# A change to a kernel

A Trainium2 kernel in raw Bass. Each change is traced through the code before it is run; then its result is given, and at the end why.

## The inputs

The reference program's inputs, by name, type and shape:

~~~text
x: float32 [16, 96, 96, 96]
L0_conv_w_mask: float32 [512, 96]
L0_conv_w_i1: float32 [288, 105]
L0_conv_b_i1: float32 [288]
L0_conv_w_i2: float32 [96, 288]
L0_conv_b_i2: float32 [96]
L0_conv_w_l1: float32 [144, 96]
L0_conv_b_l1: float32 [144]
L0_conv_w_l2: float32 [288, 144]
L0_conv_b_l2: float32 [288]
L0_conv_w_conv: float32 [96, 32]
L0_ffn_W1: float32 [384, 96]
L0_ffn_b1: float32 [384]
L0_ffn_W2: float32 [96, 384]
L0_ffn_b2: float32 [96]
~~~

## The kernel

This version passes the check below. Parts that the changes do not touch are left out, as marked.

~~~python
from contextlib import ExitStack
import concourse.bass as bass
from concourse import mybir
ALU = mybir.AluOpType
ACT = mybir.ActivationFunctionType
AX_X = mybir.AxisListType.X
F32 = mybir.dt.float32
F32R = mybir.dt.float32r
F16 = mybir.dt.float16
F8 = mybir.dt.float8e5
I32 = mybir.dt.int32
U32 = mybir.dt.uint32
P = 128
C = 96
J = 9
V = 512
NH = 3
H1 = 144
HA = 112
HB = H1 - HA
CC = 32
HID = 384
JC = J * C
JP = J * P
JM = JC + J + 1
HALF = [(0, 5), (5, 9)]
GROUPS = [(0, 2), (2, 4), (4, 6), (6, 8), (8, 9)]
NG = len(GROUPS)
NC = 9
TOK = JP // 3
LOAD, SPLIT, MATCH, SELECT, PICK, MIX, INPUT, HIDDEN, CONV, NORM, FFN, FFN2, STORE = range(13)
RING = 8
UNROLL = 8
LEAD = 16
def build(nc, x_cm, x_pm, w_mask, w_i1t, b_i1, w_i2t, b_i2, w_l1t, b_l1, w_l2, b_l2, w_convt,
# ... lines 36 to 40 left out
    with ExitStack() as ctx:
        def sb(name, shape, dt=F32):
            return ctx.enter_context(nc.sbuf_tensor(name, shape, dt))
        def sem(name):
            return ctx.enter_context(nc.semaphore(name))
        proto_rows = nc.dram_tensor("proto_rows", [V, 2 * C], F32, kind="Internal").ap()
        y_ps = [ctx.enter_context(nc.psum_tensor(f"y_ps{b}", [P, 2, 512], F32)) for b in range(2)]
        bank = [ctx.enter_context(nc.psum_tensor(f"bank{b}", [P, 512], F32)) for b in range(4)]
# ... lines 49 to 51 left out
        iota_j = sb("iota_j", [P, J])
        row_base = sb("row_base", [P, 1])
# ... lines 54 to 77 left out
        f1_b = sb("f1_b", [P, NH])
# ... lines 79 to 83 left out
        f2_b = sb("f2_b", [P, J, C], F16)
# ... lines 85 to 94 left out
        best_y = [sb(f"best_y{b}", [P, J]) for b in range(2)]
        stats = [sb(f"stats{b}", [P, J, 6]) for b in range(2)]
        m_dif = sb("m_dif", [P, J])
        m_sq = sb("m_sq", [P, J])
        m_two = sb("m_two", [P, J])
        mean2_x = [sb(f"mean2_x{b}", [P, J]) for b in range(RING)]
        mean_t = [sb(f"mean_t{b}", [P, J]) for b in range(2)]
        sq_t = sb("sq_t", [P, J])
        sq_junk = sb("sq_junk", [P, JC])
        va = sb("va", [P, 3 * J])
        ra = [sb(f"ra{b}", [P, 3 * J]) for b in range(RING)]
        r_t = sb("r_t", [P, 3 * J])
        r_u = sb("r_u", [P, 3 * J])
        r_v = sb("r_v", [P, 3 * J])
        r1 = sb("r1", [P, 3 * J])
        cosj = sb("cosj", [P, J])
        top = [sb(f"top{b}", [P, 8]) for b in range(4)]
        top_j = sb("top_j", [P, 8], U32)
        one_j = sb("one_j", [P, J])
        junk_mean = sb("junk_mean", [P, J])
        junk_rstd = sb("junk_rstd", [P, J])
        x_index = [sb(f"x_index{b}", [P, 1], U32) for b in range(2)]
        sel_mean = [sb(f"sel_mean{b}", [P, 1]) for b in range(2)]
        sel_rstd = [sb(f"sel_rstd{b}", [P, 1]) for b in range(2)]
        xsel = [sb(f"xsel{b}", [P, C]) for b in range(2)]
        xn = [sb(f"xn{b}", [P, C]) for b in range(4)]
        xnt = sb("xnt", [C, P])
        top_v = sb("top_v", [P, 8])
        w_index = [sb(f"w_index{b}", [P, 8], U32) for b in range(2)]
        wsel = [sb(f"wsel{b}", [P, 2 * C]) for b in range(2)]
        prod = sb("prod", [P, JC])
        t_dev = [sb(f"t_dev{b}", [P, JC]) for b in range(2)]
        simraw = sb("simraw", [P, J])
        rest = [sb(f"rest{b}", [P, 1]) for b in range(2)]
        wterm = sb("wterm", [P, C])
        mix_in = [sb(f"mix_in{b}", [P, C + J + 1]) for b in range(2)]
        mix_t = sb("mix_t", [C + J + 1, P])
        hid = sb("hid", [C, NH * P])
        vcs = sb("vcs", [C + 1, P])
        h1f = sb("h1f", [HA + 1, 2, P])
        h1h = sb("h1h", [HA + 1, 2, P], F32R)
        h1l = sb("h1l", [HA + 1, P], F32R)
# ... lines 137 to 144 stand in the diff
        o_pm = [sb(f"o_pm{b}", [P, JC]) for b in range(2)]
        s_mask = sem("prototypes_loaded")
        s_setup = sem("setup_loaded")
# ... lines 148 to 154 left out
        s_xp = [sem(f"xp_loaded{b}") for b in range(RING)]
        s_xh = sem("xh_ready")
        s_xl = sem("xl_ready")
        s_y = sem("y_filled")
        s_yd = sem("y_drained")
        s_dve = sem("dve_step")
        s_xi = sem("x_index_ready")
        s_xg = [sem(f"xsel_gathered{b}") for b in range(2)]
        s_xn = sem("xn_ready")
        s_xnf = sem("xnt_filled")
        s_xnt = sem("xnt_ready")
        s_ys = sem("ysel_filled")
        s_wi = sem("w_index_ready")
        s_wg = [sem(f"wsel_gathered{b}") for b in range(2)]
        s_pr = sem("prod_ready")
        s_prd = sem("prod_used")
        s_mi = sem("mix_in_ready")
# ... lines 172 to 178 left out
        s_h1h = sem("h1h_ready")
        s_h1l = sem("h1l_ready")
        s_h1s = sem("h1h_low_part_ready")
# ... lines 182 to 184 left out
        s_sq = sem("sq_t_ready")
        s_va = sem("sq_t_used")
        s_rest = sem("rest_ready")
        s_wt = sem("wterm_ready")
        s_rt = sem("root_ready")
# ... lines 190 to 194 left out
        s_y16 = sem("y16_ready")
        s_h16 = sem("h16_ready")
        s_h8 = sem("h8_ready")
        s_f2 = sem("ffn2_filled")
        s_z = sem("z16_ready")
        s_zb = sem("zb_ready")
        s_o = sem("out_ready")
        s_os = [sem(f"out_stored{b}") for b in range(2)]
        block = ctx.enter_context(nc.Block())
        class Run:
            def __init__(self, eng):
                self.eng, self.ahead = eng, None
            def live(self, s, stage):
                return self.ahead is not None or 0 <= s - stage < NT
            def wait(self, sem, value, per_slot=1):
                if self.ahead is not None:
                    assert value > 0
                    self.eng.wait_ge(sem, self.ahead * int(per_slot * UNROLL) + value)
                elif value > 0:
                    self.eng.wait_ge(sem, value)
            def landed(self, sems, t):
                n = len(sems)
                self.wait(sems[t % n], 16 * (t // n + 1), 16 / n)
            def apart(self):
                self.eng.sem_inc(s_apart, 1)
# ... lines 220 to 231 left out
                for s in range(NT, SLOTS):
                    body(s)
        class Steps:
# ... lines 235 to 246 stand in the diff
        N_SETUP = 22
        POOL_A = 5
        POOL0 = 13
# ... lines 250 to 252 left out
        def _(sp):
# ... lines 254 to 262 left out
            for i in range(3):
                sp.dma_start(l1_w[0:C, 1, HB * i:HB * (i + 1)], w_l1t[:, HA:]).then_inc(s_setup, 16)
                sp.dma_start(l1_w[C:C + 1, 1, HB * i:HB * (i + 1)], b_l1[:, HA:]).then_inc(s_setup, 16)
# ... lines 266 to 268 left out
            def slot(s):
                if run.live(s, LOAD):
                    t = s
                    run.wait(s_xh, t - 1)
                    run.wait(s_xl, t - 1)
                    sp.dma_start(xc[t % 2][:], x_cm[run.tile(t)]).then_inc(s_xc[t % 2], 16)
                if run.live(s, SPLIT):
                    t = s - SPLIT
                    run.wait(s_t, 2 * (t - RING + 1), 2)
                    sp.dma_start(xp[t % RING][:], x_pm[run.tile(t)]).then_inc(s_xp[t % RING], 16)
                if run.live(s, STORE):
                    t = s - STORE
                    run.wait(s_o, t + 1)
                    sp.dma_start(out[run.tile(t)], o_pm[t % 2][:]).then_inc(s_os[t % 2], 16)
# ... lines 283 to 287 left out
        def _(pool):
            done = [0]
            def step(ins):
                ins.then_inc(s_pool0, 1)
                done[0] += 1
                pool.wait_ge(s_pool0, done[0])
# ... lines 294 to 299 left out
            assert done[0] == POOL_A
            step(pool.iota(iota_i[:, 0:J], pattern=[[1, J]], base=0, channel_multiplier=0))
            step(pool.iota(iota_i[:, J:J + 1], pattern=[[0, 1]], base=0, channel_multiplier=J))
            for b in range(2):
                step(pool.memset(mix_in[b][:, C + J:], 1.0))
                step(pool.memset(tq[b][:], 0.0))
            step(pool.memset(va[:], 1.0))
            step(pool.memset(vcs[C:C + 1, :], 1.0))
# ... lines 308 to 314 stand in the diff
                    run.wait(s_xn, t - 1)
                    run.apart()
# ... lines 317 to 324 stand in the diff
                    run.wait(s_tf, 2 * (t - 1), 2)
                    run.apart()
                    pool.tensor_tensor(
                        tq[t % 2][:].bitcast(F8).rearrange("p (j c b) -> p j c b", j=J, b=2)[:, :, :, 1],
# ... lines 329 to 334 stand in the diff
                    run.wait(s_t, 2 * (t + 1), 2)
                    run.wait(s_tq, t - 1)
                    pool.tensor_tensor(
# ... lines 338 to 343 stand in the diff
                    run.wait(s_prd, t)
                    pool.tensor_tensor(
                        prod[:].rearrange("p (j c) -> p j c", c=C),
# ... lines 347 to 358 stand in the diff
                    run.wait(s_xh, t + 1)
# ... lines 360 to 370 stand in the diff
                    run.wait(s_mi, t - 1)
                    run.wait(s_pr, t - 1)
                    run.apart()
# ... lines 374 to 379 stand in the diff
            run = Run(act)
            for dst, src in [
                (l2_w[:, :, 0:HA], w_l2.rearrange("(c j) k -> c j k", j=J)[:, :, 0:HA]),
                *[(l2_w[:, :, HA + 1 + HB * i:HA + 1 + HB * (i + 1)],
                   w_l2.rearrange("(c j) k -> c j k", j=J)[:, :, HA:]) for i in range(3)],
                (l2_b[:], b_l2), (conv_w[:], w_convt),
                (f1_f[:], w_1t), (f1_bf[:], b_1), (f2_f[:], w_2t.rearrange("(q k) n -> k q n", q=NH)),
# ... lines 387 to 389 left out
            for n in range(4):
                k, (j0, j1) = n // 2, HALF[n % 2]
                rows = HA + 1 if k == 0 else 3 * HB
                act.wait_ge(s_pe0, 5 + n)
                act.wait_ge(s_pool0, POOL_A)
                act.copy(comb[0:rows, k, j0 * C:j1 * C], bank[n][0:rows, 0:(j1 - j0) * C]).then_inc(s_comb, 1)
            def ffn1_out(s, k):
                if run.live(s, FFN):
# ... lines 398 to 413 stand in the diff
                    j0, j1 = HALF[n]
                    run.wait(s_f2, 2 * t + n + 1, 2)
                    run.wait(s_zb, t)
                    act.copy(z16[:, j0 * C:j1 * C], bank[2 - n][:, 0:(j1 - j0) * C]).then_inc(s_z, 1)
            def turned(s, n):
                if run.live(s, NORM):
                    t = s - NORM
                    j0, j1 = HALF[n]
                    run.wait(s_tf, 2 * t + n + 1, 2)
                    run.wait(s_f1, NC * (t - 1), NC)
                    act.copy(tqt[t % 2][:, j0 * P:j1 * P], bank16[3 - n][0:C, 0:(j1 - j0) * P]).then_inc(s_tt, 1)
            def squares(s, js):
                if run.live(s, CONV):
                    t = s - CONV
                    for j in js:
                        if j == 0:
                            run.wait(s_dev, t + 1)
                            run.wait(s_va, t)
                            run.apart()
                        ins = act.activation(sq_junk[:, j * C:(j + 1) * C], t_dev[t % 2][:, j * C:(j + 1) * C],
                                             ACT.Square, accum_out=sq_t[:, j:j + 1])
                    if js[-1] == J - 1:
                        ins.then_inc(s_sq, 1)
            def vcs_out(s):
                if run.live(s, HIDDEN):
# ... lines 439 to 441 left out
                    act.activation(vcs[0:C, :], bank[1][0:C, 0:P], ACT.Tanh, bias=i2_b[:, 0:1]).then_inc(s_vcs, 1)
            def xnt_out(s):
                if run.live(s, PICK):
                    t = s - PICK
                    run.wait(s_xnf, t + 1)
                    run.wait(s_ys, t)
                    act.copy(xnt[:], bank[1][0:C, 0:P]).then_inc(s_xnt, 1)
            def mix_out(s):
                if run.live(s, INPUT):
                    t = s - INPUT
                    run.wait(s_mf, t + 1)
                    run.wait(s_i2, t)
                    act.copy(mix_t[:], bank[1][0:C + J + 1, 0:P]).then_inc(s_mt, 1)
            def high(s):
                if run.live(s, SPLIT):
                    t = s - SPLIT
                    run.landed(s_xc, t)
                    run.wait(s_y, NG * (t - 1), NG)
                    act.copy(xh[t % 2][:], xc[t % 2][:]).then_inc(s_xh, 1)
            def layer1_out(s):
                if run.live(s, HIDDEN):
# ... lines 463 to 465 left out
                    run.wait(s_h1s, t)
# ... lines 467 to 469 left out
                    act.activation(h1h[:], l1, ACT.Relu).then_inc(s_h1h, 1)
            def weighted(s):
                if run.live(s, MIX):
                    t = s - MIX
                    run.landed(s_wg, t)
                    run.wait(s_rest, t + 1)
                    run.wait(s_mi, t)
                    act.activation(wterm[:], wsel[t % 2][:, 0:C], ACT.Copy, scale=rest[t % 2][:, 0:1]).then_inc(s_wt, 1)
            def hidden1_out(s):
                if run.live(s, INPUT):
                    t = s - INPUT
                    run.wait(s_i1, t + 1)
                    run.wait(s_i2, t)
# ... lines 483 to 514 stand in the diff
            run = Run(pe)
            pe.wait_ge(s_dve0, 1)
            pe.wait_ge(s_pool0, POOL_A)
            for q in range(4):
                pe.transpose(bank[q][0:C, 0:P], proto[:, q, C:2 * C], ident[:]).then_inc(s_pe0, 1)
            pe.wait_ge(s_setup, 16 * N_SETUP)
            pe.wait_ge(s_dve0, 7)
            for n in range(4):
                k, (j0, j1) = n // 2, HALF[n % 2]
                for j in range(j0, j1):
                    w = l2_w[:, j, 0:HA + 1] if k == 0 else l2_w[:, j, HA + 1:]
                    rows = HA + 1 if k == 0 else 3 * HB
# ... lines 527 to 542 left out
            def claim(b, sem, value, per_slot=1):
# ... lines 544 to 546 left out
                reader[b] = [sem, value, per_slot]
# ... lines 548 to 550 left out
            def match(s, j):
# ... lines 552 to 566 left out
            def turn(s, n):
                if run.live(s, NORM):
                    t = s - NORM
                    j0, j1 = HALF[n]
# ... lines 571 to 576 left out
            def ffn1(s, k):
                if run.live(s, FFN):
                    t = s - FFN
                    q, r = k // 3, k % 3
                    claim(0, s_y16, NC * t + k + 1, NC)
                    if k == 0:
                        run.wait(s_tt, 2 * (t + 1), 2)
                    pe.matmul(bank[0][:, 0:TOK], f1_w[:, q * P:(q + 1) * P],
                              tqt[t % 2][:, r * TOK:(r + 1) * TOK], start=True, stop=True).then_inc(s_f1, 1)
            def ffn2(s, n):
                if run.live(s, FFN2):
                    t = s - FFN2
                    j0, j1 = HALF[n]
                    claim(2 - n, s_z, 2 * t + n + 1, 2)
                    run.wait(s_h8, NH * (t + 1), NH)
                    run.apart()
                    for j in range(j0, j1):
                        for q in range(NH):
                            last = pe.matmul(bank[2 - n][:, (j - j0) * C:(j - j0 + 1) * C],
                                             h8[t % 2][:, q, j * P:(j + 1) * P], f2_w[:, q, :],
                                             start=(q == 0), stop=(q == NH - 1))
                    last.then_inc(s_f2, 1)
            def conv(s, n):
                if run.live(s, CONV):
                    t = s - CONV
                    j0, j1 = HALF[n]
                    claim(2 + n, *((s_t, 2 * t + 1, 2) if n == 0 else (s_mean, t + 1, 1)))
                    run.wait(s_h1l, t + 1)
                    run.wait(s_h1s, t + 1)
                    c0, c1 = (0, j1 * C) if n == 0 else (j0 * C, JM)
                    for m, (a, w) in enumerate([
                            (h1h[:, 0, :], comb_hi[:, 0, c0:c1]), (h1h[:, 0, :], comb_lo[:, c0:c1]),
                            (h1l[:], comb_hi[:, 0, c0:c1]),
                            (h1h[0:3 * HB, 1, :], comb_hi[0:3 * HB, 1, c0:c1])]):
                        last = pe.matmul(bank[2 + n][:, 0:c1 - c0], a, w, start=(m == 0), stop=(m == 3))
                    last.then_inc(s_cv, 1)
# ... lines 613 to 631 left out
            def turn_x(s):
                if run.live(s, PICK):
                    t = s - PICK
                    claim(1, s_xnt, t + 1)
                    run.wait(s_xn, t + 1)
                    pe.transpose(bank[1][0:C, 0:P], xn[t % 4][:], ident[:]).then_inc(s_xnf, 1)
            def pick(s):
                if run.live(s, PICK):
# ... lines 640 to 642 left out
                    pe.matmul(bank[3][:], xnt[:], proto_t[:], start=True, stop=True).then_inc(s_ys, 1)
            def turn_mix(s):
                if run.live(s, INPUT):
                    t = s - INPUT
                    claim(1, s_mt, t + 1)
                    run.wait(s_mi, t + 1)
                    pe.transpose(bank[1][0:C + J + 1, 0:P], mix_in[t % 2][:], ident[:]).then_inc(s_mf, 1)
            def hidden1(s):
                if run.live(s, INPUT):
                    t = s - INPUT
                    claim(1, s_hid, t + 1)
                    run.wait(s_mt, t + 1)
                    for q in range(NH):
                        last = pe.matmul(bank[1][0:C, q * P:(q + 1) * P], i1_w[:, q * C:(q + 1) * C], mix_t[:],
                                         start=True, stop=True)
                    last.then_inc(s_i1, 1)
            def slot(s):
                match(s, 0)
                ffn1(s, 0)
# ... lines 662 to 675 stand in the diff
                ffn1(s, 4)
# ... lines 677 to 690 stand in the diff
        @block.vector
        def _(dve):
            run = Run(dve)
            def rsqrt_seed(va, ra, u):
                yield dve.tensor_scalar(u.bitcast(I32), va.bitcast(I32), 1, None, ALU.logical_shift_right)
                yield dve.tensor_scalar(ra.bitcast(I32), u.bitcast(I32), -1.0, float(0x5F3759DF),
                                        ALU.mult, ALU.add)
            def newton(va, ra, u, w):
                yield dve.tensor_tensor(u, ra, ra, ALU.mult)
                yield dve.scalar_tensor_tensor(w, u, -0.5, va, ALU.mult, ALU.mult)
                yield dve.scalar_tensor_tensor(ra, w, 1.5, ra, ALU.add, ALU.mult)
            once = [0]
            def step(ins):
                ins.then_inc(s_dve, 1)
                once[0] += 1
                dve.wait_ge(s_dve, once[0])
# ... lines 707 to 722 left out
            for q in range(4):
                dve.wait_ge(s_pe0, 1 + q)
                dve.tensor_copy(proto_t[:].rearrange("c (p q) -> c p q", q=4)[:, :, q],
                                bank[q][0:C, 0:P]).then_inc(s_dve0, 1)
            dve.wait_ge(s_dve0, 5)
            step(dve.tensor_copy(proto_hi[:], proto_t[:]))
            dve.tensor_tensor(proto_lo[:], proto_t[:], proto_hi[:].bitcast(F32), ALU.subtract).then_inc(s_dve0, 1)
# ... lines 730 to 746 left out
            dve.tensor_scalar(lin_w[:], bank[1][0:C + J + 1, 0:C], 0.2, None, ALU.mult).then_inc(s_dve0, 1)
            dve.wait_ge(s_comb, 4)
            step(dve.tensor_reduce(comb_sum[:], comb[:, :, 0:JC].rearrange("k h (j c) -> k h j c", c=C), AX_X, ALU.add))
            step(dve.tensor_scalar(comb[:, :, JC:JC + J], comb_sum[:], 1.0 / C, None, ALU.mult))
            step(dve.tensor_copy(comb_hi[:], comb[:]))
            dve.tensor_tensor(comb_lo[:], comb[:, 0, :], comb_hi[:, 0, :].bitcast(F32), ALU.subtract)
            dve.tensor_tensor(comb_hi[2 * HB:3 * HB, 1, :], comb[2 * HB:3 * HB, 1, :],
                              comb_hi[2 * HB:3 * HB, 1, :].bitcast(F32), ALU.subtract).then_inc(s_dve0, 1)
            dve.wait_ge(s_pool0, POOL0)
            dve.tensor_copy(ident16[:], ident[:]).then_inc(s_dve0, 1)
            step(dve.tensor_copy(iota_j[:], iota_i[:, 0:J]))
# ... lines 758 to 771 stand in the diff
                    for j in js:
                        if j == 0:
# ... lines 774 to 785 stand in the diff
                    t = s - CONV
                    j0, j1 = HALF[n]
# ... lines 788 to 931 stand in the diff
def kernel(x, L0_conv_w_mask, L0_conv_w_i1, L0_conv_b_i1, L0_conv_w_i2, L0_conv_b_i2, L0_conv_w_l1,
           L0_conv_b_l1, L0_conv_w_l2, L0_conv_b_l2, L0_conv_w_conv, L0_ffn_W1, L0_ffn_b1, L0_ffn_W2,
           L0_ffn_b2):
# ... lines 935 to 962 left out
~~~

## The check

Each version is built for the chip and then run in the instruction-level simulator with its race detector on. The run must end, and the outputs must be finite and agree with the reference within bounds. A version can fail by a data race, a semaphore race, a deadlock, NaN or inf, wrong values, a read of memory that it has not written, or a refusal by the build. The simulator fills memory that was never written with NaN and refuses most reads of bytes that still belong to an earlier tile.

## Change 1, to the kernel above

~~~diff
--- before.py
+++ after.py
@@ -137,8 +137,8 @@
         t_pm = [sb(f"t_pm{b}", [P, JC]) for b in range(RING)]
         tq = [sb(f"tq{b}", [P, JC], F16) for b in range(2)]
         tqt = [sb(f"tqt{b}", [C, JP], F16) for b in range(2)]
-        y16 = sb("y16", [P, NH, 3, TOK + 8], F16)
-        h16 = sb("h16", [P, NH, J, P + 8], F16)
+        y16 = [sb(f"y16{b}", [P, NH, JP], F16) for b in range(2)]
+        h16 = sb("h16", [P, NH, JP], F16)
         h8 = [sb(f"h8{b}", [P, NH, JP], F8) for b in range(2)]
         z16 = sb("z16", [P, JC], F16)
         zb = sb("zb", [P, JC], F16)
@@ -235,12 +235,12 @@
             def __init__(self, run, per_slot):
                 self.run, self.per_slot, self.n = run, per_slot, 0
                 self.kept = {}
-            def done(self, ins):
+            def done(self, name, ins):
                 ins.then_inc(s_dve, 1)
                 self.n += 1
-                return self.n
-            def need(self, n):
-                self.run.wait(s_dve, n, self.per_slot)
+                self.kept[name] = self.n
+            def need(self, name):
+                self.run.wait(s_dve, self.kept[name], self.per_slot)
             def skip(self, slots):
                 self.n += slots * self.per_slot
                 self.kept = {k: n + slots * self.per_slot for k, n in self.kept.items()}
@@ -308,7 +308,7 @@
             assert done[0] == POOL0
             pool.wait_ge(s_tab, 16)
             run = Run(pool)
-            def slot(s):
+            def gather_x(s):
                 if run.live(s, SELECT):
                     t = s - SELECT
                     run.wait(s_xi, t + 1)
@@ -317,8 +317,10 @@
                     pool.indirect_dma_start(
                         out=xsel[t % 2][:], out_offset=None, in_=x_rows,
                         in_offset=bass.IndirectOffsetOnAxis(ap=x_index[t % 2][:, 0:1], axis=0)).then_inc(s_xg[t % 2], 16)
+            def lock(s):
                 if run.live(s, MATCH) or run.live(s, NORM):
                     run.wait(s_rt, s - MATCH + 1)
+            def t_norm(s):
                 if run.live(s, NORM):
                     t = s - NORM
                     run.wait(s_dev, t + 1)
@@ -329,6 +331,7 @@
                         t_dev[t % 2][:].rearrange("p (j c) -> p j c", c=C),
                         ra[(s - MATCH) % RING][:, 2 * J:3 * J].unsqueeze(2).to_broadcast([P, J, C]), ALU.mult,
                         saturate=False).then_inc(s_tq, 1)
+            def t_center(s):
                 if run.live(s, CONV):
                     t = s - CONV
                     run.wait(s_mean, t + 1)
@@ -338,6 +341,7 @@
                         t_dev[t % 2][:].rearrange("p (j c) -> p j c", c=C),
                         t_pm[t % RING][:].rearrange("p (j c) -> p j c", c=C),
                         mean_t[t % 2][:].unsqueeze(2).to_broadcast([P, J, C]), ALU.subtract).then_inc(s_dev, 1)
+            def product(s):
                 if run.live(s, MIX):
                     t = s - MIX
                     run.landed(s_wg, t)
@@ -347,12 +351,14 @@
                         xp[t % RING][:].rearrange("p (j c) -> p j c", c=C),
                         wsel[t % 2][:, C:2 * C].unsqueeze(1).to_broadcast([P, J, C]),
                         ALU.mult).then_inc(s_pr, 1)
+            def output(s):
                 if run.live(s, STORE):
                     t = s - STORE
                     run.wait(s_zb, t + 1)
                     run.wait(s_t, 2 * (t + 1), 2)
                     run.landed(s_os, t - 2)
                     pool.tensor_tensor(o_pm[t % 2][:], t_pm[t % RING][:], zb[:], ALU.add).then_inc(s_o, 1)
+            def low_x(s):
                 if run.live(s, SPLIT):
                     t = s - SPLIT
                     run.landed(s_xc, t)
@@ -360,11 +366,13 @@
                     run.wait(s_y, NG * (t - 1), NG)
                     pool.tensor_tensor(xl[t % 2][:], xc[t % 2][:], xh[t % 2][:].bitcast(F32),
                                        ALU.subtract).then_inc(s_xl, 1)
+            def low_h(s):
                 if run.live(s, HIDDEN):
                     t = s - HIDDEN
                     run.wait(s_h1h, t + 1)
                     run.wait(s_cv, 2 * t, 2)
                     pool.tensor_tensor(h1l[:], h1f[:, 0, :], h1h[:, 0, :].bitcast(F32), ALU.subtract).then_inc(s_h1l, 1)
+            def gather_w(s):
                 if run.live(s, PICK):
                     t = s - PICK
                     run.wait(s_wi, t + 1)
@@ -374,6 +382,16 @@
                     pool.indirect_dma_start(
                         out=wsel[t % 2][:], out_offset=None, in_=proto_rows,
                         in_offset=bass.IndirectOffsetOnAxis(ap=w_index[t % 2][:, 0:1], axis=0)).then_inc(s_wg[t % 2], 16)
+            def slot(s):
+                lock(s)
+                gather_x(s)
+                t_norm(s)
+                t_center(s)
+                output(s)
+                product(s)
+                low_x(s)
+                low_h(s)
+                gather_w(s)
             run.slots(slot)
         @block.scalar
         def _(act):
@@ -398,16 +416,15 @@
                     t = s - FFN
                     q, r = k // 3, k % 3
                     run.wait(s_f1, NC * t + k + 1, NC)
-                    run.wait(s_h16, NH * (t - 1) + q + 1, NH)
-                    act.copy(y16[:, q, r, 0:TOK], bank[0][:, 0:TOK]).then_inc(s_y16, 1)
-            def hidden8(s, stage, q):
-                if run.live(s, stage):
-                    t = s - stage
+                    run.wait(s_h16, NH * (t - 2) + q + 1, NH)
+                    act.copy(y16[t % 2][:, q, r * TOK:(r + 1) * TOK], bank[0][:, 0:TOK]).then_inc(s_y16, 1)
+            def hidden8(s, q):
+                if run.live(s, FFN2):
+                    t = s - FFN2
                     run.wait(s_h16, NH * t + q + 1, NH)
                     run.wait(s_f2, 2 * (t - 1), 2)
                     run.apart()
-                    act.activation(h8[t % 2][:, q, :].rearrange("p (j l) -> p j l", l=P), h16[:, q, :, 0:P], ACT.Copy,
-                                   saturate=False).then_inc(s_h8, 1)
+                    act.activation(h8[t % 2][:, q, :], h16[:, q, :], ACT.Copy, saturate=False).then_inc(s_h8, 1)
             def ffn2_out(s, n):
                 if run.live(s, FFN2):
                     t = s - FFN2
@@ -483,32 +500,31 @@
                     act.activation(hid[:], bank[1][0:C, 0:NH * P], ACT.Relu).then_inc(s_hid, 1)
             def slot(s):
                 ffn1_out(s, 0)
-                hidden8(s, FFN2, 1)
                 vcs_out(s)
                 high(s)
+                xnt_out(s)
                 ffn1_out(s, 1)
-                xnt_out(s)
+                hidden8(s, 0)
+                mix_out(s)
                 ffn1_out(s, 2)
-                mix_out(s)
                 layer1_out(s)
-                hidden8(s, FFN2, 2)
                 ffn1_out(s, 3)
+                hidden8(s, 1)
+                ffn1_out(s, 4)
+                turned(s, 0)
+                hidden8(s, 2)
+                turned(s, 1)
+                weighted(s)
+                ffn1_out(s, 5)
+                ffn2_out(s, 0)
+                ffn1_out(s, 6)
                 hidden1_out(s)
-                weighted(s)
-                ffn1_out(s, 4)
-                squares(s, range(0, 2))
-                turned(s, 0)
-                ffn1_out(s, 5)
-                turned(s, 1)
-                squares(s, range(2, 3))
-                hidden8(s, FFN, 0)
-                ffn1_out(s, 6)
-                squares(s, range(3, 5))
-                ffn2_out(s, 0)
+                squares(s, range(0, 3))
+                ffn2_out(s, 1)
+                squares(s, range(3, 6))
                 ffn1_out(s, 7)
-                squares(s, range(5, 9))
-                ffn2_out(s, 1)
                 ffn1_out(s, 8)
+                squares(s, range(6, 9))
             run.slots(slot)
         @block.tensor
         def _(pe):
@@ -662,14 +678,14 @@
                 hidden2(s)
                 conv(s, 0)
                 match(s, 1)
+                conv(s, 1)
+                turn_x(s)
                 ffn1(s, 1)
-                turn_x(s)
-                conv(s, 1)
                 match(s, 2)
+                turn_mix(s)
                 ffn1(s, 2)
-                turn_mix(s)
+                match(s, 3)
                 layer1(s)
-                match(s, 3)
                 ffn1(s, 3)
                 hidden1(s)
                 match(s, 4)
@@ -677,14 +693,14 @@
                 turn(s, 0)
                 match(s, 5)
                 ffn1(s, 5)
+                match(s, 6)
                 turn(s, 1)
                 pick(s)
-                match(s, 6)
+                ffn2(s, 0)
                 ffn1(s, 6)
-                ffn2(s, 0)
                 match(s, 7)
+                ffn2(s, 1)
                 ffn1(s, 7)
-                ffn2(s, 1)
                 match(s, 8)
                 ffn1(s, 8)
             run.slots(slot, skip)
@@ -758,14 +774,144 @@
             step(dve.tensor_copy(row_base[:], iota_i[:, J:J + 1]))
             steps = Steps(run, STEPS)
             steps.n = once[0]
-            steps.kept["base"] = once[0]
-            def best_of_512(s, g):
-                t = s - MATCH
-                n = NG * t + g
-                j0, j1 = GROUPS[g]
-                run.wait(s_y, n + 1, NG)
-                return dve.tensor_reduce(best_y[t % 2][:, j0:j1], y_ps[n % 2][:, 0:j1 - j0, :], AX_X,
-                                         ALU.max).then_inc(s_yd, 1)
+            def cos(s):
+                if run.live(s, SELECT):
+                    t = s - SELECT
+                    run.wait(s_rt, t + 1)
+                    run.wait(s_yd, NG * (t + 1), NG)
+                    steps.done("cos", dve.tensor_tensor(cosj[:], best_y[t % 2][:], ra[t % RING][:, 0:J], ALU.mult))
+            def best_cos(s):
+                if run.live(s, SELECT):
+                    t = s - SELECT
+                    steps.need("cos")
+                    run.apart()
+                    steps.done("top", dve.max(top[t % 4][:], cosj[:]))
+            def best_j(s):
+                if run.live(s, SELECT):
+                    t = s - SELECT
+                    steps.need("top")
+                    run.apart()
+                    steps.done("top_j", dve.max_index(top_j[:], top[t % 4][:], cosj[:]))
+            def index(s):
+                if run.live(s, SELECT):
+                    t = s - SELECT
+                    steps.need("top_j")
+                    dve.tensor_tensor(x_index[t % 2][:], top_j[:, 0:1], row_base[:], ALU.add).then_inc(s_xi, 1)
+            def one_hot(s):
+                if run.live(s, SELECT):
+                    steps.need("top_j")
+                    steps.done("one", dve.tensor_scalar(one_j[:], iota_j[:], top_j[:, 0:1], None, ALU.is_equal))
+            def pick_mean(s):
+                if run.live(s, SELECT):
+                    t = s - SELECT
+                    steps.need("one")
+                    dve.tensor_tensor_reduce(junk_mean[:], one_j[:], mean2_x[t % RING][:], 0.5, 0.0, ALU.mult, ALU.add,
+                                             sel_mean[t % 2][:])
+            def pick_root(s):
+                if run.live(s, SELECT):
+                    t = s - SELECT
+                    steps.done("sel", dve.tensor_tensor_reduce(
+                        junk_rstd[:], one_j[:], ra[t % RING][:, J:2 * J], 1.0, 0.0, ALU.mult, ALU.add, sel_rstd[t % 2][:]))
+            def next_rows(s):
+                if run.live(s, SELECT):
+                    steps.done("rows", dve.tensor_scalar(row_base[:], row_base[:], float(JP), None, ALU.add))
+            def low_part(s):
+                if run.live(s, CONV):
+                    run.wait(s_h1h, s - CONV + 1)
+                    dve.tensor_tensor(h1h[0:HB, 1, :], h1f[0:HB, 1, :], h1h[0:HB, 1, :].bitcast(F32),
+                                      ALU.subtract).then_inc(s_h1s, 1)
+            def x_dif(s):
+                if run.live(s, MATCH):
+                    st = stats[(s - MATCH) % 2]
+                    steps.need("x")
+                    steps.done("dif", dve.tensor_tensor(m_dif[:], st[:, :, 1], st[:, :, 4], ALU.subtract))
+            def x_two(s):
+                if run.live(s, MATCH):
+                    st = stats[(s - MATCH) % 2]
+                    steps.done("two", dve.tensor_tensor(m_two[:], st[:, :, 2], st[:, :, 5], ALU.add))
+            def x_mean(s):
+                if run.live(s, MATCH):
+                    t = s - MATCH
+                    st = stats[t % 2]
+                    steps.done("mean", dve.tensor_tensor(mean2_x[t % RING][:], st[:, :, 1], st[:, :, 4], ALU.add))
+            def x_sq(s):
+                if run.live(s, MATCH):
+                    steps.need("dif")
+                    steps.done("sq", dve.scalar_tensor_tensor(m_sq[:], m_dif[:], C / 4.0, m_dif[:], ALU.mult, ALU.mult))
+            def x_norm(s):
+                if run.live(s, MATCH):
+                    steps.need("sq")
+                    steps.done("norm", dve.tensor_tensor(va[:, 0:J], m_two[:], m_sq[:], ALU.add))
+            def x_var(s):
+                if run.live(s, MATCH):
+                    steps.need("norm")
+                    steps.done("va", dve.tensor_scalar(va[:, J:2 * J], va[:, 0:J], 1.0 / C, 1e-6, ALU.mult, ALU.add))
+            def t_var(s):
+                if run.live(s, NORM):
+                    run.wait(s_sq, s - NORM + 1)
+                    dve.tensor_scalar(va[:, 2 * J:], sq_t[:], 1.0 / C, 1e-5, ALU.mult, ALU.add).then_inc(s_va, 1)
+            def mix_sims(s):
+                if run.live(s, INPUT):
+                    t = s - INPUT
+                    steps.need("sim")
+                    dve.tensor_tensor(mix_in[t % 2][:, C:C + J], simraw[:], ra[t % RING][:, 0:J],
+                                      ALU.mult).then_inc(s_prd, 1)
+            def mix_row(s):
+                if run.live(s, INPUT):
+                    t = s - INPUT
+                    run.wait(s_wt, t + 1)
+                    dve.scalar_tensor_tensor(mix_in[t % 2][:, 0:C], xn[t % 4][:], top[t % 4][:, 0:1], wterm[:],
+                                             ALU.mult, ALU.add).then_inc(s_mi, 1)
+            def remainder(s):
+                if run.live(s, MIX):
+                    t = s - MIX
+                    dve.tensor_scalar(rest[t % 2][:], top[t % 4][:, 0:1], -1.0, 1.0, ALU.mult, ALU.add).then_inc(s_rest, 1)
+            def normed_x(s):
+                if run.live(s, PICK):
+                    t = s - PICK
+                    run.landed(s_xg, t)
+                    steps.need("sel")
+                    dve.tensor_scalar(xn[t % 4][:], xsel[t % 2][:], sel_mean[t % 2][:, 0:1], sel_rstd[t % 2][:, 0:1],
+                                      ALU.subtract, ALU.mult).then_inc(s_xn, 1)
+            def ffn2_bias(s):
+                if run.live(s, STORE):
+                    t = s - STORE
+                    run.wait(s_z, 2 * (t + 1), 2)
+                    run.wait(s_o, t)
+                    dve.tensor_tensor(zb[:], z16[:], f2_b[:].rearrange("p j c -> p (j c)"), ALU.add).then_inc(s_zb, 1)
+            def root(s, k):
+                if run.live(s, MATCH) or run.live(s, NORM):
+                    r = ra[(s - MATCH) % RING]
+                    if k == 0:
+                        if run.live(s, MATCH):
+                            steps.need("va")
+                        if run.live(s, NORM):
+                            run.wait(s_va, s - NORM + 1)
+                        steps.done("r", dve.tensor_scalar(r_t[:].bitcast(I32), va[:].bitcast(I32), 1, None,
+                                                          ALU.logical_shift_right))
+                        return
+                    steps.need("r")
+                    if k == 8:
+                        dve.scalar_tensor_tensor(r[:], r_u[:], 5.0, r1[:], ALU.add, ALU.mult).then_inc(s_rt, 1)
+                        return
+                    steps.done("r", [
+                        lambda: dve.tensor_scalar(r[:].bitcast(I32), r_t[:].bitcast(I32), -1.0, float(0x5F3759DF),
+                                                  ALU.mult, ALU.add),
+                        lambda: dve.tensor_tensor(r_t[:], r[:], r[:], ALU.mult),
+                        lambda: dve.scalar_tensor_tensor(r_u[:], r_t[:], -0.5 * 0.375, va[:], ALU.mult, ALU.mult),
+                        lambda: dve.scalar_tensor_tensor(r1[:], r_u[:], 1.5 * 0.375, r[:], ALU.add, ALU.mult),
+                        lambda: dve.tensor_tensor(r_t[:], r1[:], r1[:], ALU.mult),
+                        lambda: dve.scalar_tensor_tensor(r_v[:], r_t[:], 1 / 0.375 ** 2, va[:], ALU.mult, ALU.mult),
+                        lambda: dve.scalar_tensor_tensor(r_u[:], r_v[:], -10.0 / 3, r_v[:], ALU.add, ALU.mult),
+                    ][k - 1]())
+            def y_max(s, g):
+                if run.live(s, MATCH):
+                    t = s - MATCH
+                    n = NG * t + g
+                    j0, j1 = GROUPS[g]
+                    run.wait(s_y, n + 1, NG)
+                    dve.tensor_reduce(best_y[t % 2][:, j0:j1], y_ps[n % 2][:, 0:j1 - j0, :], AX_X,
+                                      ALU.max).then_inc(s_yd, 1)
             def x_stats(s, js):
                 if run.live(s, SPLIT):
                     t = s - SPLIT
@@ -774,12 +920,13 @@
                             run.landed(s_xp, t)
                         ins = dve.bn_stats(stats[t % 2][:, j, :], xp[t % RING][:, j * C:(j + 1) * C])
                     if js[-1] == J - 1:
-                        steps.kept["x"] = steps.done(ins)
-            def ffn_bias(s, stage, q):
-                if run.live(s, stage):
-                    t = s - stage
+                        steps.done("x", ins)
+            def ffn_bias(s, q):
+                if run.live(s, FFN2):
+                    t = s - FFN2
                     run.wait(s_y16, NC * t + 3 * (q + 1), NC)
-                    dve.tensor_scalar(h16[:, q, :, 0:P], y16[:, q, :, 0:TOK], f1_b[:, q:q + 1], 0.0, ALU.add,
+                    run.wait(s_h8, NH * (t - 1) + q + 1, NH)
+                    dve.tensor_scalar(h16[:, q, :], y16[t % 2][:, q, :], f1_b[:, q:q + 1], 0.0, ALU.add,
                                       ALU.max).then_inc(s_h16, 1)
             def residual(s, n):
                 if run.live(s, CONV):
@@ -788,144 +935,78 @@
                     run.wait(s_cv, 2 * t + n + 1, 2)
                     dve.tensor_tensor(t_pm[t % RING][:, j0 * C:j1 * C], bank[2 + n][:, 0:(j1 - j0) * C],
                                       xp[t % RING][:, j0 * C:j1 * C], ALU.add).then_inc(s_t, 1)
-            def slot(s):
-                M, S, K, X, I, N, N2, O = (s - z for z in (MATCH, SELECT, PICK, MIX, INPUT, CONV, NORM, STORE))
-                match, select, pick, mix, inp, conv, norm, store = (
-                    run.live(s, z) for z in (MATCH, SELECT, PICK, MIX, INPUT, CONV, NORM, STORE))
-                some = match or norm
-                r, st = ra[M % RING], stats[M % 2]
-                begin = steps.n
-                if select:
-                    rs = ra[S % RING]
-                    run.wait(s_rt, S + 1)
-                    run.wait(s_yd, NG * (S + 1), NG)
-                    d = steps.done(dve.tensor_tensor(cosj[:], best_y[S % 2][:], rs[:, 0:J], ALU.mult))
-                if conv:
-                    run.wait(s_h1h, N + 1)
-                    dve.tensor_tensor(h1h[0:HB, 1, :], h1f[0:HB, 1, :], h1h[0:HB, 1, :].bitcast(F32),
-                                      ALU.subtract).then_inc(s_h1s, 1)
-                if select:
-                    steps.need(d)
-                    run.apart()
-                    d = steps.done(dve.max(top[S % 4][:], cosj[:]))
-                if match:
-                    steps.need(steps.kept["x"])
-                    d_dif = steps.done(dve.tensor_tensor(m_dif[:], st[:, :, 1], st[:, :, 4], ALU.subtract))
-                    d_two = steps.done(dve.tensor_tensor(m_two[:], st[:, :, 2], st[:, :, 5], ALU.add))
-                if select:
-                    steps.need(d)
-                    run.apart()
-                    d = steps.done(dve.max_index(top_j[:], top[S % 4][:], cosj[:]))
-                if match:
-                    steps.need(d_dif)
-                    d_sq = steps.done(dve.scalar_tensor_tensor(m_sq[:], m_dif[:], C / 4.0, m_dif[:], ALU.mult, ALU.mult))
-                if inp:
-                    steps.need(steps.kept["sim"])
-                    dve.tensor_tensor(mix_in[I % 2][:, C:C + J], simraw[:], ra[I % RING][:, 0:J],
-                                      ALU.mult).then_inc(s_prd, 1)
-                if select:
-                    steps.need(d)
-                    dve.tensor_tensor(x_index[S % 2][:], top_j[:, 0:1], row_base[:], ALU.add).then_inc(s_xi, 1)
-                if match:
-                    steps.need(d_sq)
-                    d_m2 = steps.done(dve.tensor_tensor(va[:, 0:J], m_two[:], m_sq[:], ALU.add))
-                if store:
-                    run.wait(s_z, 2 * (O + 1), 2)
-                    run.wait(s_o, O)
-                    dve.tensor_tensor(zb[:], z16[:], f2_b[:].rearrange("p j c -> p (j c)"), ALU.add).then_inc(s_zb, 1)
-                if inp:
-                    run.wait(s_wt, I + 1)
-                    dve.scalar_tensor_tensor(mix_in[I % 2][:, 0:C], xn[I % 4][:], top[I % 4][:, 0:1], wterm[:],
-                                             ALU.mult, ALU.add).then_inc(s_mi, 1)
-                if norm:
-                    run.wait(s_sq, N2 + 1)
-                    dve.tensor_scalar(va[:, 2 * J:], sq_t[:], 1.0 / C, 1e-5, ALU.mult, ALU.add).then_inc(s_va, 1)
-                if match:
-                    steps.need(d_m2)
-                    d_va = steps.done(dve.tensor_scalar(va[:, J:2 * J], va[:, 0:J], 1.0 / C, 1e-6, ALU.mult, ALU.add))
-                if pick:
-                    run.landed(s_xg, K)
-                    steps.need(steps.kept["sel"])
-                    dve.tensor_scalar(xn[K % 4][:], xsel[K % 2][:], sel_mean[K % 2][:, 0:1], sel_rstd[K % 2][:, 0:1],
-                                      ALU.subtract, ALU.mult).then_inc(s_xn, 1)
-                if select:
-                    d_one = steps.done(dve.tensor_scalar(one_j[:], iota_j[:], top_j[:, 0:1], None, ALU.is_equal))
-                seed = rsqrt_seed(va[:], r[:], r_t[:])
-                if some:
-                    if match:
-                        steps.need(d_va)
-                    if norm:
-                        run.wait(s_va, N2 + 1)
-                    d_va = steps.done(next(seed))
-                if select:
-                    steps.need(d_one)
-                    dve.tensor_tensor_reduce(junk_mean[:], one_j[:], mean2_x[S % RING][:], 0.5, 0.0, ALU.mult, ALU.add,
-                                             sel_mean[S % 2][:])
-                if some:
-                    steps.need(d_va)
-                    d_va = steps.done(next(seed))
-                if select:
-                    steps.kept["sel"] = steps.done(dve.tensor_tensor_reduce(
-                        junk_rstd[:], one_j[:], rs[:, J:2 * J], 1.0, 0.0, ALU.mult, ALU.add, sel_rstd[S % 2][:]))
-                if some:
-                    steps.need(d_va)
-                    d_va = steps.done(dve.tensor_tensor(r_t[:], r[:], r[:], ALU.mult))
-                if select:
-                    steps.done(dve.tensor_scalar(row_base[:], row_base[:], float(JP), None, ALU.add))
-                if some:
-                    steps.need(d_va)
-                    d_va = steps.done(dve.scalar_tensor_tensor(r_u[:], r_t[:], -0.5 * 0.375, va[:], ALU.mult, ALU.mult))
-                if mix:
-                    dve.tensor_scalar(rest[X % 2][:], top[X % 4][:, 0:1], -1.0, 1.0, ALU.mult, ALU.add).then_inc(s_rest, 1)
-                if some:
-                    steps.need(d_va)
-                    d_va = steps.done(dve.scalar_tensor_tensor(r1[:], r_u[:], 1.5 * 0.375, r[:], ALU.add, ALU.mult))
-                if match:
-                    steps.done(dve.tensor_tensor(mean2_x[M % RING][:], st[:, :, 1], st[:, :, 4], ALU.add))
-                if some:
-                    steps.need(d_va)
-                    d_va = steps.done(dve.tensor_tensor(r_t[:], r1[:], r1[:], ALU.mult))
-                    steps.need(d_va)
-                    d_va = steps.done(dve.scalar_tensor_tensor(r_v[:], r_t[:], 1 / 0.375 ** 2, va[:], ALU.mult, ALU.mult))
-                    steps.need(d_va)
-                    d_va = steps.done(dve.scalar_tensor_tensor(r_u[:], r_v[:], -10.0 / 3, r_v[:], ALU.add, ALU.mult))
-                    steps.need(d_va)
-                    dve.scalar_tensor_tensor(r[:], r_u[:], 5.0, r1[:], ALU.add, ALU.mult).then_inc(s_rt, 1)
-                residual(s, 0)
-                if match:
-                    best_of_512(s, 0)
-                residual(s, 1)
-                if conv:
-                    dve.scalar_tensor_tensor(mean_t[N % 2][:], mean2_x[N % RING][:], 0.5,
+            def t_mean(s):
+                if run.live(s, CONV):
+                    t = s - CONV
+                    dve.scalar_tensor_tensor(mean_t[t % 2][:], mean2_x[t % RING][:], 0.5,
                                              bank[3][:, JC - HALF[1][0] * C:JC - HALF[1][0] * C + J],
                                              ALU.mult, ALU.add).then_inc(s_mean, 1)
-                ffn_bias(s, FFN2, 2)
-                if match:
-                    best_of_512(s, 1)
+            def best_v(s):
+                if run.live(s, PICK):
+                    run.wait(s_ys, s - PICK + 1)
+                    run.apart()
+                    steps.done("top_v", dve.max(top_v[:], bank[3][:]))
+            def v_index(s):
+                if run.live(s, PICK):
+                    t = s - PICK
+                    steps.need("top_v")
+                    run.apart()
+                    dve.max_index(w_index[t % 2][:], top_v[:], bank[3][:]).then_inc(s_wi, 1)
+            def sims(s):
+                if run.live(s, MIX):
+                    run.wait(s_pr, s - MIX + 1)
+                    steps.done("sim", dve.tensor_reduce(
+                        simraw[:], prod[:].rearrange("p (j c) -> p j c", c=C), AX_X, ALU.add))
+            def slot(s):
+                begin = steps.n
+                low_part(s)
+                cos(s)
+                ffn_bias(s, 0)
+                best_cos(s)
+                x_dif(s)
+                best_j(s)
+                ffn_bias(s, 1)
+                ffn_bias(s, 2)
+                x_two(s)
+                x_sq(s)
+                index(s)
+                mix_sims(s)
+                mix_row(s)
+                t_var(s)
+                x_norm(s)
+                normed_x(s)
+                x_var(s)
+                ffn2_bias(s)
+                one_hot(s)
+                root(s, 0)
+                pick_mean(s)
+                root(s, 1)
+                pick_root(s)
+                root(s, 2)
+                next_rows(s)
+                root(s, 3)
+                remainder(s)
+                root(s, 4)
+                x_mean(s)
+                root(s, 5)
+                root(s, 6)
+                root(s, 7)
+                root(s, 8)
+                residual(s, 0)
+                y_max(s, 0)
+                residual(s, 1)
+                t_mean(s)
                 x_stats(s, [0, 1, 2])
-                ffn_bias(s, FFN, 0)
+                y_max(s, 1)
                 x_stats(s, [3, 4])
-                if match:
-                    best_of_512(s, 2)
-                ffn_bias(s, FFN, 1)
-                if pick:
-                    run.wait(s_ys, K + 1)
-                    run.apart()
-                    d_top = steps.done(dve.max(top_v[:], bank[3][:]))
+                y_max(s, 2)
                 x_stats(s, [5])
-                if pick:
-                    steps.need(d_top)
-                    run.apart()
-                    dve.max_index(w_index[K % 2][:], top_v[:], bank[3][:]).then_inc(s_wi, 1)
                 x_stats(s, [6, 7, 8])
-                if match:
-                    best_of_512(s, 3)
-                if mix:
-                    run.wait(s_pr, X + 1)
-                    steps.kept["sim"] = steps.done(dve.tensor_reduce(
-                        simraw[:], prod[:].rearrange("p (j c) -> p j c", c=C), AX_X, ALU.add))
-                if match:
-                    best_of_512(s, 4)
+                best_v(s)
+                v_index(s)
+                y_max(s, 3)
+                sims(s)
+                y_max(s, 4)
                 if run.ahead is not None:
                     assert steps.n - begin == STEPS, steps.n - begin
             run.slots(slot, steps.skip)
~~~

### Trace

1. Hunks in order.
 - Buffers: `y16` becomes two `[P, NH, JP]` F16 tensors; `h16` loses its 8-element padding.
 - `Steps`: `done(name, ins)` stores the count; `need(name)` looks it up.
 - Pool: the slot body becomes functions; `lock` now precedes `gather_x`, and `output` precedes `product`.
 - ACT: `ffn1_out` waits `s_h16` at `NH * (t - 2)`; all of `hidden8` runs at FFN2; the slot is reordered.
 - PE: `conv(s, 1)`, `match`, `turn(s, 1)`, `ffn2` move (banks 1 to 3, `y_ps`).
 - DVE: functions replace the inline body; `root(s, k)` replaces the seed generator; all `ffn_bias` is at FFN2 with a new `s_h8` wait.

2. Space and shapes. JP = 1152, so each new FFN tensor takes 3 × 1152 × 2 = 6912 bytes per partition, three in all: 20736. Before: 3 × 3 × 392 × 2 = 7056 plus 3 × 9 × 136 × 2 = 7344, together 14400. Growth is 6336 bytes; the total cannot be formed because allocations are left out. Index mapping: `ffn1_out` writes `r * TOK:(r + 1) * TOK` with TOK = 384, so r = 0..2 fills 0..1151 of row q. `ffn_bias` reads all 1152, `hidden8` copies all 1152, and `ffn2` takes `j * P`. The old (3, 384) and (9, 128) views flatten to this order, so values keep their positions.

3. Are all `y16` and `h16` hazards covered? RAW: `ffn_bias(q)` waits `s_y16` for 9t+3, 9t+6, 9t+9; `ffn1_out` increments once per k, so q = 2 needs k = 8. WAR on `y16[t % 2]`: `ffn1_out` of tile t waits 3(t-2)+q+1, and `ffn_bias` increments in order q = 0, 1, 2, so tile t-2's read of that q is done. For t = 0, 1 the value is not positive and is skipped: the buffer is fresh. WAR on single `h16`: tile t waits `s_h8` at 3(t-1)+q+1, the `hidden8` read of the same q one tile earlier. RAW on `h16`: `hidden8` waits 3t+q+1. `h8[t % 2]`: `s_f2` at 2(t-1) means tile t-2's both `ffn2` halves. In the loop s is at least 16, so t is at least 5 and every value is positive; UNROLL = 8 keeps parities. All close.

4. Does the `s_dve` count still equal STEPS? Removed body: cos, max, dif, two, max_index, sq, m2, va, one, two seeds, six root steps, sel, row_base, mean2, top_v, x, sim: 23. New: cos, top, dif, top_j, two, sq, norm, va, one (9); root k = 0..7 (8); sel, rows, mean, x, top_v, sim (6): 23. The list index `k - 1` gives seed for k = 1 and r_u for k = 7; k = 8 increments `s_rt`. "base" has no printed `need`.

5. Is a value read before its named step? `x_norm` reads `m_two` and waits only "sq". In the slot `x_two` precedes `x_sq`, so the sq count includes two. `one_hot` now has `need("top_j")` itself. `pick_root` follows `pick_mean`, which waited "one". "sel", "x" and "sim" come from the slot before, and `skip` shifts them all. `root(s, 0)` waits "va" and `s_va`, covering all of `va`; in the tail only `s_va`, with the first two thirds left from earlier tiles. `r_t` is rewritten at k = 2 and 5 after a "r" wait covering the prior reader. No open read.

6. Can Pool's earlier `lock` close a cycle? `gather_x(s)` now waits for `root(s, 8)`. Before it on DVE stands `normed_x(s)`, which waits `s_xg` for tile s-4, gathered in slot s-1. `mix_row(s)` waits `s_wt` from `weighted` in slot s-1, `ffn2_bias(s)` waits `s_z` from slot s-1, and `t_var(s)` waits `s_sq` from slot s-1. Root therefore needs nothing from Pool in slot s. `output(s)` waits `zb` (before root on DVE); `product(s)` waits `s_prd` for `mix_sims(s)`, also before root. No cycle.

7. PE against ACT in one slot: does an ACT wait precede what PE needs? ACT `turned(s, 1)` now stands before `ffn1_out(s, 5)`, while PE runs `ffn1(s, 5)` before `turn(s, 1)`. `ffn1(s, 5)` claims bank 0 on the reader of k = 4, and `ffn1_out(s, 4)` precedes `turned(s, 0)`; so PE passes. `match(s, 6)` needs `y_ps` buffer freed by group 1: `y_max(s, 1)` on DVE needs `match(s, 3)`, already issued, and `residual`, `t_mean` need only both `conv`. `turn(s, 1)` uses bank 2, whose last reader before it is `layer1_out(s)`. `ffn2(s, 0)` needs all three `hidden8`, which precede `turned(s, 1)` on ACT, and its bank claim needs that `turned(s, 1)`. Then `ffn1(s, 6)` needs `ffn1_out(s, 5)`, which comes before `ffn2_out(s, 0)`. `ffn2(s, 1)` claims bank 1 on `hidden1_out`, ACT's entry before the squares; PE's `hidden1` came before `match(s, 4)`. `ffn2_out(s, 1)` precedes `ffn1_out(s, 7)`, matching PE. The chain runs through.

8. Early part of the slot: `conv(s, 1)` claims bank 3, whose last reader is `v_index(s - 1)`; `s_h1l` comes from `low_h(s - 1)` and `s_h1s` from `low_part(s)`, now first on DVE. `turn_x(s)` needs `normed_x(s)`; before it DVE runs three `ffn_bias` needing `ffn1_out(s - 1, 8)` and `hidden8` of slot s-1. `xnt_out` holds ACT meanwhile, and DVE needs no later ACT of slot s there. `hidden8(s, 0)` needs the early `ffn_bias(s, 0)`. The claim bookkeeping and `layer1`'s bank are left out.

9. Do the moves drop a transitive order? `hidden1_out` keeps its `s_i2` wait. `mix_in[t % 2]` against `turn_mix` two tiles back: DVE's `y_max` or `residual` of slot s-1 waited on PE instructions issued after `turn_mix(s - 2)`; the Trainium skill states that matmuls complete in program order. `w_index[t % 2]` against the older gather: `mix_row(s)` waits `s_wt`, whose `weighted` waited for that landing, before `v_index(s)`. `t_dev[t % 2]` against the squares of t-2: `t_norm` passed `lock`, whose root waited `s_va` after `s_sq`. All hold.

10. Legality: Pool still touches no PSUM, as the skill requires since it cannot access PSUM; the new contiguous F16 operands are plain SBUF ones on ACT and DVE, and `f1_b` keeps its per-partition slice.

11. Weighing: no printed line fails. The riskiest new access is `ffn_bias` overwriting single `h16` one tile later, closed by `run.wait(s_h8, NH * (t - 1) + q + 1, NH)`; the remaining risk is the 6336 bytes and the unseen claims. The forecast is a pass.

Verdict before the run: it passes the check (chance of passing: 88 in 100).

### Result

The version passed the check. It also gave the right result on a Trainium2 chip.

## Why change 1 passed

A near version failed with a data race:

~~~text
RaceCondition: Single-core race (core 0)
READ(m_two) without proper synchronization with prior op WRITE(m_two) which is DVE instruction #75, but this READ is only synchronized with DVE instructions through #74.
Prior Instruction I-7541 : DVE TensorTensor out=[dt.float32@m_two_set:[[9, 128], [1, 9]]] in=[dt.float32@stats0_set+2:[[54, 128], [6, 9]], dt.float32@stats0_set+5:[[54, 128], [6, 9]]] op=AluOpType.add  update:S[dve_step]++1
Current Instruction I-7543 : DVE TensorTensor wait:S[dve_step]>=40 out=[dt.float32@va_set:[[27, 128], [1, 9]]] in=[dt.float32@m_two_set:[[9, 128], [1, 9]], dt.float32@m_sq_set:[[9, 128], [1, 9]]] op=AluOpType.add  update:S[dve_step]++1
~~~

From that version to this one (the hunks that bear on the fault; 4 others are left out):

~~~diff
--- before.py
+++ after.py
@@ -960,22 +960,22 @@
             def slot(s):
                 begin = steps.n
+                low_part(s)
                 cos(s)
-                low_part(s)
+                ffn_bias(s, 0)
                 best_cos(s)
-                ffn_bias(s, 0)
                 x_dif(s)
                 best_j(s)
                 ffn_bias(s, 1)
+                ffn_bias(s, 2)
+                x_two(s)
                 x_sq(s)
-                x_two(s)
+                index(s)
                 mix_sims(s)
-                index(s)
-                ffn_bias(s, 2)
-                x_norm(s)
-                ffn2_bias(s)
                 mix_row(s)
                 t_var(s)
+                x_norm(s)
+                normed_x(s)
                 x_var(s)
-                normed_x(s)
+                ffn2_bias(s)
                 one_hot(s)
                 root(s, 0)
~~~

The place that broke in the near version is `m_two`. `x_two` writes it, and `x_norm` reads it while waiting only on `steps.need("sq")`. No wait names "two". The order in `slot` keeps it right: `x_two(s)` stands directly before `x_sq(s)`. `steps.done` counts upward, so the value stored for "sq" already includes the increment of `x_two`, and one wait covers both operands.

The near version had `x_sq(s)` first and `x_two(s)` after it. Its "sq" count then stops one short of `x_two`. The message shows exactly this: I-7543, the add of `m_two` and `m_sq` into `va`, waits `S[dve_step]>=40` and is synchronized only through DVE #74, while I-7541, the writer of `m_two`, is #75. The pair is named, so the cause is certain.

The old kernel was protected the same way: `d_two` was issued right after `d_dif`, before `d_sq`, and `need(d_sq)` covered both.

The rule, that on VectorE a same-engine read after write with no explicit drain between needs a semaphore, comes from the message and from the VectorE page. That page also says one intervening DVE op removed the stale read in its measurement; whether the near version goes wrong on a chip is not shown.

The trace in hindsight. Step 5 decided it: "`x_two` precedes `x_sq`, so the sq count includes two", which is the exact order whose reversal failed in the near version. Step 11 names `h16` as the riskiest access instead; that wait closes its hazard, but the near run failed at `m_two`. Recounted: 20736 less 14400 is 6336 bytes, and old and new slot both make 23 counted DVE steps.

Steps 7 and 8 rested on the left-out claim code, step 3 on the left-out loop start for "at least 16", and step 4 on the left-out value of STEPS. The pass settles the open space total, the claims and the STEPS assertion for this build.

To carry over. When instructions on VectorE are reordered and a consumer waits on a single named count, check for every operand that its writer is issued at or before the instruction whose count is awaited.
